# A change to a kernel

A Trainium2 kernel in raw Bass for eight cores. Each change is traced through the code before it is run; then its result is given, and at the end why.

## The inputs

From the reference program:

~~~python
kernel_name = 'mk_prb_d1_jaxref_1024_c22093'
def setup_inputs(seed: int = 0):
    np.random.seed(seed)
    _w = jnp.asarray
    def _L0_attn_setup():
        import jax, jax.numpy as jnp
        import numpy as np
        BSZ, T, DM, N = (8, 4096, 1024, 64)
        LN_EPS = 1e-05
        key = jax.random.key(seed)
        ks = jax.random.split(key, 7)
        return {'x': jax.random.normal(ks[0], (BSZ, T, DM), jnp.float32), 'log_A': jax.random.normal(ks[1], (DM, N), jnp.float32) * 0.01 - 4.0, 'B_param': jax.random.normal(ks[2], (DM, N), jnp.float32) * 0.01, 'C_param': jax.random.normal(ks[3], (DM, N), jnp.float32) * 0.01, 'D_param': jnp.ones((DM,), jnp.float32), 'log_dt': jax.random.normal(ks[4], (DM,), jnp.float32) * 0.01 - 4.0, 'ln_gamma': jnp.ones((DM,), jnp.float32), 'ln_beta': jnp.zeros((DM,), jnp.float32), 'W_out': jax.random.normal(ks[5], (DM, DM), jnp.float32) / np.sqrt(DM).astype(np.float32), 'b_out': jnp.zeros((DM,), jnp.float32)}
    _L0_attn_in = _L0_attn_setup()
    def _L0_ffn_setup():
        import jax, jax.numpy as jnp
        import numpy as np
        EMB = 1024
        FF = 4 * EMB
        def _ternary(w):
            scale = jnp.maximum(jnp.mean(jnp.abs(w)), 1e-08)
            w_t = jnp.clip(jnp.round(w / scale), -1.0, 1.0)
            return w + jax.lax.stop_gradient(w_t - w)
        key = jax.random.key(seed)
        kx, k1, k2, kb1, kb2 = jax.random.split(key, 5)
        x = jax.random.normal(kx, (4, 2048, EMB), dtype=jnp.float32)
        lim1 = 1.0 / np.sqrt(EMB)
        lim2 = 1.0 / np.sqrt(FF)
        W1 = jax.random.uniform(k1, (FF, EMB), jnp.float32, -lim1, lim1)
        b1 = jax.random.uniform(kb1, (FF,), jnp.float32, -lim1, lim1)
        W2 = jax.random.uniform(k2, (EMB, FF), jnp.float32, -lim2, lim2)
        b2 = jax.random.uniform(kb2, (EMB,), jnp.float32, -lim2, lim2)
        return {'x': x, 'W1': W1, 'b1': b1, 'W2': W2, 'b2': b2}
    _L0_ffn_in = _L0_ffn_setup()
    _d = {
        "L0_attn_x": _L0_attn_in["x"],
        "L0_attn_log_A": _L0_attn_in["log_A"],
        "L0_attn_B_param": _L0_attn_in["B_param"],
        "L0_attn_C_param": _L0_attn_in["C_param"],
        "L0_attn_D_param": _L0_attn_in["D_param"],
        "L0_attn_log_dt": _L0_attn_in["log_dt"],
        "L0_attn_ln_gamma": _L0_attn_in["ln_gamma"],
        "L0_attn_ln_beta": _L0_attn_in["ln_beta"],
        "L0_attn_W_out": _L0_attn_in["W_out"],
        "L0_attn_b_out": _L0_attn_in["b_out"],
        "L0_ffn_W1": _L0_ffn_in["W1"],
        "L0_ffn_b1": _L0_ffn_in["b1"],
        "L0_ffn_W2": _L0_ffn_in["W2"],
        "L0_ffn_b2": _L0_ffn_in["b2"],
    }
    _x0 = _d["L0_attn_x"]
    _d["L0_attn_x"] = jax.random.normal(jax.random.fold_in(jax.random.key(seed), 1), (8, 2048, 1024), dtype=_x0.dtype)
    del _x0
    return _d
~~~

## The kernel

This version passes the check below. Parts that the changes do not touch are left out, as marked.

~~~python
import math
import numpy as np
from contextlib import ExitStack
import concourse.bass as bass
import concourse.mybir as mybir
from concourse.bass_utils import run_bass_kernel_spmd
F32 = mybir.dt.float32
BF16 = mybir.dt.bfloat16
FP8 = mybir.dt.float8e4
U8 = mybir.dt.uint8
U32 = mybir.dt.uint32
AF = mybir.ActivationFunctionType
ALU = mybir.AluOpType
AX = mybir.AxisListType
T, D, NS, L, M, FF = 2048, 1024, 64, 128, 16, 4096
NU = 4
KX = 5
NKX = KX + 1
PAIRS = [(k, j) for k in range(NKX) for j in range(k + 1)]
NR = len(PAIRS)
NV = NR + NKX + 1
RW = 64
LAM0 = math.exp(-8.0)
TSn = 2048.0
EPS = 1e-5
NB, BT, NF, NP = 4, 512, 32, 16
ONE8, MINUS8 = 56.0, 184.0
NRES = 7
W1_ORDER = [7, 8, 9, 0, 10, 11, 1, 12, 13, 2, 14, 3, 4, 15, 5, 6]
W1_RANK = {p: i for i, p in enumerate(W1_ORDER)}
STREAM_SLOT = {7: 2, 8: 1, 9: 0, 10: 2, 11: 1, 12: 0, 13: 1, 14: 0, 15: 0}
STREAM_PREV = {10: 7, 11: 8, 12: 9, 13: 11, 14: 12, 15: 14}
STREAM_USE = {p: sum(1 for q in STREAM_SLOT if q < p and STREAM_SLOT[q] == STREAM_SLOT[p])
              for p in STREAM_SLOT}
NMR = 2 * NKX
CW = (NKX + 1) * NMR
RWID = 3 * 512 + 3 * 128
K_ORDER = [0, 1, NU] + list(range(2, NU))
BC_ORDER = [NU] + list(range(NU))
CUTS = [slice(0, 512), slice(512, 1024)]
RES_ORDER = [0, 1, 2, 3] + [e for q in range(2, M // 2) for e in (2 * q + 1, 2 * q)]
PRODUCTS = ["m1", "m5", "m2", "m6", "m3", "m4", "m7"]
NQ = M // 2
N_TOT2 = 74
W2_ORDER = list(range(3, NP)) + [0, 1, 2]
# ... lines 46 to 83 left out
def build_nc():
    nc = bass.Bass("TRN2", target_bir_lowering=False)
    def din(name, shape):
        return nc.dram_tensor(name, shape, F32, kind="ExternalInput")
# ... lines 88 to 102 left out
    out_t = nc.dram_tensor("out", [T, D], F32, kind="ExternalOutput")
    scr_yw = nc.dram_tensor("scr_yw", [T, D], F32)
    cur = [16512]
    def place(size):
        at = cur[0]
        cur[0] = at + (size + 31) // 32 * 32
        assert cur[0] <= 229344, cur[0]
        return at
    def at(name, cols, dt, offset):
        return nc.alloc_sbuf_tensor_at(name, [128, cols], dt, offset=offset)
# ... lines 113 to 136 left out
    p2 = [at("p2_0", 2048, F32, a_XT), at("p2_1", 2048, F32, a_R),
          at("p2_2", 2048, F32, a_XT + 8192)]
# ... lines 139 to 146 left out
    S = at("S", 8 * NR, F32, a_H1 + 30720)
# ... lines 148 to 151 left out
    PF = at("PF", (NU + 1) * 128, F32, a_H2 + 28672)
    wv = [at("wv0", M * 128, BF16, a_H2 + 24576), at("wv1", M * 128, BF16, a_R)]
    PP = [at(f"PP{i}", (NU + 1) * 128, BF16, a_R + 4096 + 1280 * i) for i in range(2)]
# ... lines 155 to 173 left out
    bs = [at("bs0", 16 * 512, FP8, a_XT + 16384), at("bs1", 16 * 512, FP8, a_XT),
          at("bs2", 16 * 512, FP8, a_XT + 8192)]
    fold = [at(f"fold{i}", 512, F32, a_XT + 28672 + 2048 * i) for i in range(2)]
    as_ = [at("as0", 16 * 128, BF16, a_R), at("as1", 16 * 128, BF16, a_R + 4096),
           at("as2", 16 * 128, BF16, a_XT + 24576)]
    w2h = w2q8.ap().rearrange("p (i j n d) -> p j n i d", i=16, j=2, n=2, d=512)
    h0t = h[0].ap().rearrange("p (k i j t) -> p k j i t", k=4, i=16, j=2, t=128)
    def h_block(e, f):
        b, tk = e // 4, e % 4
        if b == 0:
            return h[0][:, tk * 4096 + f * 128:tk * 4096 + (f + 1) * 128]
        return h[b][:, f * BT + tk * 128:f * BT + (tk + 1) * 128]
    def h_half(e, j):
        b, tk = e // 4, e % 4
        if b == 0:
            return h0t[:, tk, j, :, :]
        return h[b].ap().rearrange("p (i j k t) -> p k j i t", i=16, j=2, k=4, t=128)[:, tk, j, :, :]
    def halves_of(t_, width):
        return t_.ap().rearrange("p (i d) -> p i d", d=width)
    def a_sum_at(q):
        if q == 0:
            return [halves_of(t_, 128) for t_ in as_]
        return [halves_of(as_[2], 128), h_half(1, 0), h_half(1, 1)]
    def slot_of(e):
        return e % 4
    def slot_use(e):
        return e // 4 + 1
    mb = [at(f"mb{i}", 2048, U8, a_MB + 2048 * i) for i in range(2)]
# ... lines 202 to 204 left out
    def small(name, cols, dt=F32):
        return at(name, cols, dt, place(cols * (2 if dt == BF16 else 4)))
# ... lines 207 to 228 left out
    pX = nc.alloc_psum_tensor("pX", [128, 1024], F32)
    pQ = nc.alloc_psum_tensor("pQ", [128, 1024], F32)
    pY = nc.alloc_psum_tensor("pY", [128, 1024], F32)
    pW = nc.alloc_psum_tensor("pW", [128, 1024], F32)
# ... lines 233 to 238 left out
    def sem(name):
        return st.enter_context(nc.semaphore(name))
    def quad_banks(q):
        t0, t1 = (pW, pX) if q % 2 == 1 else (pQ, pY)
        return {"a": t0[:, 0:512], "b": t0[:, 512:1024],
                "c": t1[:, 0:512], "d": t1[:, 512:1024]}
    def products_done(q, name):
        return 7 * q + PRODUCTS.index(name) + 1
    def bc_row(t, off, n=128, width=D):
        return bass.AP(t, off, [[0, n], [1, width]])
    with st:
# ... lines 250 to 306 left out
        s_copy = sem("s_copy")
        s_xs = sem("s_xs")
        d_acc = [sem(f"d_acc{i}") for i in range(4)]
        s_fold = sem("s_fold")
        s_q1 = sem("s_q1")
        s_q2 = sem("s_q2")
        s_mm1 = sem("s_mm1")
        s_gelu = sem("s_gelu")
        s_mm2 = sem("s_mm2")
        s_ep = sem("s_ep")
        s_bias = sem("s_bias")
        s_bs = sem("s_bs")
        s_as = sem("s_as")
        s_part = sem("s_part")
        with nc.Block() as blk:
            @blk.sync
            def _(sy):
# ... lines 324 to 330 left out
                def load_x(c):
                    sy.wait_ge(s_xn, c - 3)
                    sy.dma_start(gx[c % 4][:, :],
                                 x_in.ap()[c * 128:(c + 1) * 128, :]).then_inc(d_xl[c % 4], 16)
                def load_w1_sum(p):
# ... lines 336 to 343 left out
                    else:
                        sl = STREAM_SLOT[p]
                        if p in STREAM_PREV:
                            sy.wait_ge(s_ab1, W1_RANK[STREAM_PREV[p]] + 1)
                        sy.dma_start(rw[sl][:, :], src).then_inc(d_rw[sl], 16)
                load_x(4)
                load_x(5)
# ... lines 351 to 371 left out
                def load_w2_sum(i):
                    if i < 4:
                        sy.wait_ge(s_q1, 3 + i + 1)
                    else:
                        sy.wait_ge(s_ab2, i - 3)
                    sy.dma_start(kr[i % 4][:, :],
                                 w2_in.ap()[W2_ORDER[i], :, :]).then_inc(d_kr[i % 4], 16)
                def load_w2(n):
                    if n == 0:
                        sy.wait_ge(s_mm1, NF)
                    elif n == 1:
                        sy.wait_ge(s_ssm, M)
                    elif n == 2:
                        sy.wait_ge(s_mm1, 2 * NF)
                    else:
                        sy.wait_ge(s_q2, n + 1)
                    sy.dma_start(p2[n % 3][:, :], w2_in.ap()[3 + n, :, :]).then_inc(d_p2[n % 3], 16)
                for n in (0, 1, 3, 4, 2, 5, 6, 7, 8):
                    load_w1_again(n)
# ... lines 391 to 394 left out
                for n in range(2, NP - 3):
                    load_w2(n)
                sy.wait_ge(s_q2, NP)
                sy.dma_start(bo_bc[:, :], bc_row(bout, 0)).then_inc(d_bias, 16)
                sy.dma_start(b2_bc[:, :], bc_row(b2, 0)).then_inc(d_bias, 16)
                def load_xr(e):
                    i = slot_of(e)
                    sy.dma_start(xr[i][:, :],
                                 x_in.ap()[e * 128:(e + 1) * 128, :]).then_inc(d_xy[i], 16)
                def store(e):
                    i = slot_of(e)
                    sy.dma_start(out_t.ap()[e * 128:(e + 1) * 128, :],
                                 xr[i][:, :]).then_inc(d_out[i], 16)
                def wait_store(e):
                    sy.wait_ge(d_out[slot_of(e)], 16 * slot_use(e))
                sy.wait_ge(s_bias, 1)
                sy.wait_ge(s_mm2, products_done(0, "m1"))
                load_xr(0)
                sy.wait_ge(s_mm2, products_done(0, "m5"))
                load_xr(1)
                sy.wait_ge(s_mm2, products_done(0, "m7"))
                load_xr(2)
                load_xr(3)
                for q in range(NQ - 1):
                    sy.wait_ge(s_ep, 4 * q + 3)
                    store(2 * q + 1)
                    sy.wait_ge(s_ep, 4 * q + 4)
                    store(2 * q)
                    if q + 2 < NQ:
                        wait_store(2 * q + 1)
                        load_xr(2 * q + 5)
                        wait_store(2 * q)
                        load_xr(2 * q + 4)
                sl = slice((M - 2) * 128, (M - 1) * 128)
                i = slot_of(M - 2)
                sy.wait_ge(s_ep, 4 * NQ - 3)
                sy.dma_start(out_t.ap()[sl, 512:1024], xr[i][:, 512:1024]).then_inc(d_out[i], 16)
                sy.wait_ge(s_ep, 4 * NQ - 1)
                store(M - 1)
                sy.wait_ge(s_ep, 4 * NQ)
                sy.dma_start(out_t.ap()[sl, 0:512], xr[i][:, 0:512]).then_inc(d_out[i], 16)
                for e in range(M - 4, M):
                    sy.wait_ge(d_out[slot_of(e)],
                               16 * (slot_use(e) + (1 if e == M - 2 else 0)))
            @blk.gpsimd
            def _(gp):
                gp.memset(wv[0][:, :], 0.0)
                gp.memset(wv[1][:, :], 0.0)
                gp.memset(Va[0][:, :], 0.0)
                gp.memset(Va[1][:, :], 0.0).then_inc(s_zero, 1)
                gp.dma_start(cID[:, :], cID_in.ap()).then_inc(d_cid, 16)
                gp.dma_start(sel8[0:2 * NU, :], cS_in.ap()).then_inc(d_sel, 16)
                gp.dma_start(cQ[:, :], cQ_in.ap()).then_inc(d_tab, 16)
                gp.dma_start(PF[:, :], cP_in.ap()).then_inc(d_tab, 16)
                gp.wait_ge(s_zero, 1)
                gp.dma_start(wv[0][0:NV, :], cWE_in.ap()).then_inc(d_we, 16)
                gp.dma_start(wv[1][RW:RW + NV, :], cWE_in.ap()).then_inc(d_we, 16)
                gp.wait_ge(d_x[1], 16)
                for q in range(4):
                    gp.dma_start(woT[:, q * 2048:(q + 1) * 2048],
                                 wo_in.ap()[q, :, :]).then_inc(d_wo[q // 2], 16)
                def store_yw(i):
                    gp.wait_ge(s_yWev, i + 1)
                    gp.dma_start(scr_yw.ap()[i * 128:(i + 1) * 128, :],
                                 yws[i % 2][:, :]).then_inc(d_yw[i % 2], 16)
                for i in range(M):
                    store_yw(i)
                for i in range(2):
                    gp.wait_ge(d_yw[i], 16 * 8)
                def add_projection(e):
                    i = slot_of(e)
                    gp.wait_ge(s_xs, RES_ORDER.index(e) + 1)
                    gp.dma_start(xr[i][:, :], scr_yw.ap()[e * 128:(e + 1) * 128, :],
                                 accum_op=ALU.add).then_inc(d_acc[i], 16)
                for q in range(NQ):
                    add_projection(RES_ORDER[2 * q])
                    add_projection(RES_ORDER[2 * q + 1])
            @blk.scalar
            def _(ac):
                ac.dma_start(gh[0:2 * NU, :], bass.AP(rows_in, 512, [[0, NU], [RWID, 2], [1, 512]])
# ... lines 475 to 485 left out
                def gm_evict(i):
                    k = BC_ORDER[i]
                    ac.wait_ge(s_bc, i + 1)
                    ps = pW if i % 2 == 0 else pY
                    ac.activation(gm[k][:, :], ps[:, :], AF.Copy, bias=0.0,
                                  scale=1.0).then_inc(s_gm, 1)
                def sqrt1(g):
                    ac.wait_ge(s_var, g + 1)
                    ac.activation(sd.ap().unsqueeze(2)[:, 2 * g:2 * g + 2, :],
                                  mv3[:, 2 * g:2 * g + 2, 1:2], AF.Sqrt,
                                  bias=cst[:, 2:3]).then_inc(s_sq1, 1)
                def sqrt2(g):
                    ac.wait_ge(s_rs, g + 1)
                    ac.activation(sd2[:, 2 * g:2 * g + 2], y2[:, 2 * g:2 * g + 2], AF.Sqrt,
                                  bias=cst[:, 2:3]).then_inc(s_sq2, 1)
                def normalise(c):
                    ac.wait_ge(s_rs, c // 2 + 1)
                    if c >= 4:
                        ac.wait_ge(s_Q, c - 3)
                    ac.activation(xn[c % 4][:, :], gx[c % 4][:, :], AF.Identity,
                                  bias=sb[:, c:c + 1],
                                  scale=rstd[:, c:c + 1]).then_inc(s_xn, 1)
                def xT_evict(c):
                    ac.wait_ge(s_T, c + 1)
                    if c == 8:
                        ac.wait_ge(s_ab1, W1_RANK[10] + 1)
                    if c == 12:
                        ac.wait_ge(s_ab1, W1_RANK[13] + 1)
                    ac.activation(xT[:, c * 1024:(c + 1) * 1024], xbank[c % 2],
                                  AF.Copy, bias=0.0, scale=1.0).then_inc(s_xTev, 1)
                def VT_evict(c):
                    ac.wait_ge(s_vtr, c + 1)
                    if c >= 2:
                        ac.wait_ge(s_ssm, c - 1)
                    ac.activation(VTs[c % 2][:, :], vbank[:, 0:512], AF.Copy,
                                  bias=0.0, scale=1.0).then_inc(s_vt, 1)
# ... lines 522 to 538 left out
                def yT_evict(i):
                    ac.wait_ge(s_ssm, i + 1)
                    if i >= 2:
                        ac.wait_ge(s_wout, i - 1)
                    ac.activation(yT[i % 2][:, :], pY[:, :], AF.Copy,
                                  bias=0.0, scale=1.0).then_inc(s_yTev, 1)
                def yW_evict(i):
                    ac.wait_ge(s_wout, i + 1)
                    if i >= 2:
                        ac.wait_ge(d_yw[i % 2], 16 * (i // 2))
                    ac.activation(yws[i % 2][:, :], pO[i][:, :], AF.Copy,
                                  bias=0.0, scale=1.0).then_inc(s_yWev, 1)
# ... lines 551 to 598 left out
                def gelu(b, f):
                    n = b * NF + f
                    ac.wait_ge(s_mm1, n + 1)
                    if b == 0:
                        dst = h0t[:, :, f % 2, f // 2, :]
                        src = pA[n % 8].rearrange("p (k t) -> p k t", k=4)
                    else:
                        dst = h[b][:, f * BT:(f + 1) * BT]
                        src = pA[n % 8]
                    ac.activation(dst, src, AF.Gelu,
                                  bias=b1s[:, f:f + 1]).then_inc(s_gelu, 1)
                def abs2(i):
                    ac.wait_ge(d_kr[i % 4], 16 * (i // 4 + 2))
                    if i < 13:
                        dst = kr[i % 4]
                    else:
                        ac.wait_ge(s_ab2, i)
                        dst = junk
                    ac.activation(dst[:, :], kr[i % 4][:, :], AF.Abs,
                                  accum_out=ab2[:, i:i + 1]).then_inc(s_ab2, 1)
# ... lines 619 to 622 left out
                        if done < NP and b * NF + f == 24 + 3 * done:
                            abs2(done)
                            done += 1
                def copy_partial(q, i, name, bank):
                    ac.wait_ge(s_mm2, products_done(q, name))
                    ac.activation(fold[i][:, :], quad_banks(q)[bank], AF.Copy, bias=0.0,
                                  scale=1.0).then_inc(s_copy, 1)
                def scale_residual(e):
                    i = slot_of(e)
                    ac.wait_ge(d_xy[i], 16 * slot_use(e))
                    ac.activation(xr[i][:, :], xr[i][:, :], AF.Identity, bias=sb[:, e:e + 1],
                                  scale=sa[:, e:e + 1]).then_inc(s_xs, 1)
                for q in range(NQ):
                    if q == 1:
                        scale_residual(2)
                        scale_residual(3)
                    if q >= 1:
                        ac.wait_ge(s_fold, q)
                    copy_partial(q, 0, "m5", "a")
                    copy_partial(q, 1, "m2", "b")
                    if q == 0:
                        scale_residual(0)
                        scale_residual(1)
                    elif q + 1 < NQ:
                        scale_residual(2 * q + 3)
                        scale_residual(2 * q + 2)
            @blk.vector
            def _(dv):
                dv.memset(cst[:, 0:1], 0.0)
# ... lines 652 to 657 left out
                def stats(c):
                    if c < 4:
                        dv.wait_ge(d_x[c], 16)
                    else:
                        dv.wait_ge(d_xl[c % 4], 16 * (c // 4))
                    dv.bn_stats(bns[:, c * 12:c * 12 + 6], gx[c % 4][:, 0:512])
                    dv.bn_stats(bns[:, c * 12 + 6:c * 12 + 12], gx[c % 4][:, 512:1024])
                def aggregate(g):
                    dv.bn_aggr(mv[:, 4 * g:4 * g + 2], bns[:, 24 * g:24 * g + 12])
                    dv.bn_aggr(mv[:, 4 * g + 2:4 * g + 4],
                               bns[:, 24 * g + 12:24 * g + 24]).then_inc(s_var, 1)
                def stats_pair(g):
                    stats(2 * g)
                    stats(2 * g + 1)
                    dv.drain()
                    aggregate(g)
# ... lines 674 to 687 left out
                def finish_pair2(g):
                    cs = slice(2 * g, 2 * g + 2)
                    dv.wait_ge(s_sq2, g + 1)
                    dv.reciprocal(rstd2[:, cs], sd2[:, cs])
                    dv.drain()
                def power(k):
                    dv.tensor_tensor(wk[k][:, :], wk[k - 1][:, :], lG[:, :],
                                     ALU.mult).then_inc(s_w, 1)
# ... lines 696 to 742 left out
                def make_V(c):
                    dv.wait_ge(s_Q, c)
                    if c == 1:
                        dv.tensor_copy(S3[:, :, :], q3).then_inc(s_S, 1)
                    else:
                        dv.tensor_tensor(S3[:, :, :], S3[:, :, :], q3, ALU.add).then_inc(s_S, 1)
                    dv.drain()
                    if c >= 2:
                        dv.wait_ge(s_vtr, c - 1)
                    dv.tensor_tensor(v3[c % 2][:, :, 0:NR], S3[:, :, :], m3[:, :, :],
                                     ALU.mult).then_inc(s_vm, 1)
# ... lines 754 to 796 left out
                def set_threshold(src, o):
                    dv.tensor_scalar(thr[:, o:o + 1], src, 1.0 / (FF * D), 1e-8,
                                     ALU.mult, ALU.max)
                    dv.drain()
                    dv.tensor_scalar(thr[:, o + 1:o + 2], thr[:, o:o + 1], 0.5, None, ALU.mult)
                    dv.tensor_scalar(thr[:, o + 2:o + 3], thr[:, o:o + 1], -0.5, None, ALU.mult)
                    dv.drain()
                def quant(src, dst8, dstw, p, o, done):
                    cs = slice(p * 2048, (p + 1) * 2048)
                    ws = slice(p * 512, (p + 1) * 512)
                    dv.tensor_scalar(mb[p % 2][:, :], src[:, :], thr[:, o + 2:o + 3], MINUS8,
                                     ALU.is_lt, ALU.mult)
                    dv.tensor_scalar(dst8[:, cs], src[:, :], thr[:, o + 1:o + 2], ONE8,
                                     ALU.is_gt, ALU.mult)
                    dv.drain()
                    dv.tensor_tensor(dstw[:, ws], dstw[:, ws], mbw[p % 2],
                                     ALU.bitwise_or).then_inc(done, 1)
                dv.wait_ge(s_ab1, NP)
                dv.tensor_reduce(tot[:, 0:1], ab1[:, :], AX.X, ALU.add).then_inc(s_tot1, 1)
                dv.wait_ge(s_sc, 1)
                set_threshold(pQ[:, 0:1], 0)
                for p in range(NP):
# ... lines 819 to 826 left out
                    quant(src, w1qu, w1qw, p, 0, s_q1)
                dv.wait_ge(s_ab2, NP)
                dv.tensor_reduce(tot[:, 1:2], ab2[:, :], AX.X, ALU.add).then_inc(s_tot2, 1)
                dv.wait_ge(s_sc, 2)
                dv.tensor_copy(tot[:, 2:3], pA[(N_TOT2 + 4) % 8][:, 0:1]).then_inc(s_thr2, 1)
                dv.drain()
                set_threshold(tot[:, 2:3], 4)
                for p in range(NP):
# ... lines 835 to 840 left out
                    quant(src, w2qu, w2qw, p, 4, s_q2)
                def b_sum(dst, in0, in1, op, part, parts):
                    c = 16 // parts
                    cs = slice(part * c, (part + 1) * c)
                    return dv.tensor_tensor(dst[:, cs, :], in0[:, cs, :], in1[:, cs, :], op, saturate=False)
                bs3 = [halves_of(bs[i], 512) for i in range(3)]
                def prep(e):
                    i = slot_of(e)
                    dv.wait_ge(d_acc[i], 16 * slot_use(e))
                    dv.tensor_tensor(xr[i][:, :], xr[i][:, :], bo_bc[:, :], ALU.add)
                def a_sum_1(q):
                    dv.tensor_tensor(a_sum_at(q)[0], h_half(2 * q, 0), h_half(2 * q + 1, 1),
                                     ALU.add).then_inc(s_as, 1)
                def a_sum_2(q):
                    dv.tensor_tensor(a_sum_at(q)[1], h_half(2 * q, 0), h_half(2 * q, 1),
                                     ALU.add).then_inc(s_as, 1)
                def a_sum_3(q):
                    dv.tensor_tensor(a_sum_at(q)[2], h_half(2 * q + 1, 0), h_half(2 * q + 1, 1),
                                     ALU.add).then_inc(s_as, 1)
                def a_differences(q):
                    dv.tensor_tensor(h_half(2 * q + 1, 0), h_half(2 * q + 1, 0),
                                     h_half(2 * q, 0), ALU.subtract).then_inc(s_as, 1)
                    dv.tensor_tensor(h_half(2 * q, 1), h_half(2 * q, 1),
                                     h_half(2 * q + 1, 1), ALU.subtract).then_inc(s_as, 1)
                def quad(q):
                    i1, i2 = slot_of(2 * q), slot_of(2 * q + 1)
                    lo, hi = CUTS
                    bank = quad_banks(q)
                    x11, x12 = xr[i1][:, lo], xr[i1][:, hi]
                    x21, x22 = xr[i2][:, lo], xr[i2][:, hi]
                    dv.wait_ge(s_copy, 2 * q + 2)
                    dv.tensor_tensor(fold[0][:, :], fold[0][:, :], fold[1][:, :], ALU.add)
                    dv.drain()
                    dv.tensor_tensor(fold[1][:, :], bank["c"], fold[0][:, :],
                                     ALU.subtract).then_inc(s_part, 1)
                    if q + 1 < NQ:
                        a_sum_1(q + 1)
                        if q == 0:
                            dv.wait_ge(s_mm2, products_done(0, "m6"))
                        a_sum_2(q + 1)
                        if q > 0:
                            a_sum_3(q + 1)
                            a_differences(q + 1)
                    prep(2 * q)
                    prep(2 * q + 1)
                    dv.drain()
                    dv.tensor_tensor(x11, x11, fold[0][:, :], ALU.subtract)
                    dv.tensor_tensor(x22, x22, fold[1][:, :], ALU.add).then_inc(s_fold, 1)
                    dv.drain()
                    dv.wait_ge(s_mm2, products_done(q, "m3"))
                    dv.tensor_tensor(x12, x12, bank["a"], ALU.add).then_inc(s_ep, 1)
                    dv.tensor_tensor(x22, x22, bank["a"], ALU.add)
                    dv.drain()
                    dv.tensor_tensor(x22, x22, bank["d"], ALU.add).then_inc(s_ep, 1)
                    dv.wait_ge(s_mm2, products_done(q, "m4"))
                    if q == 0:
                        a_sum_3(1)
                        a_differences(1)
                    dv.tensor_tensor(x21, x21, bank["b"], ALU.add).then_inc(s_ep, 1)
                    dv.tensor_tensor(x11, x11, bank["b"], ALU.add)
                    dv.drain()
                    dv.wait_ge(s_mm2, products_done(q, "m7"))
                    dv.tensor_tensor(x11, x11, bank["c"], ALU.add).then_inc(s_ep, 1)
                dv.drain()
                dv.wait_ge(s_mm1, 3 * NF)
                b_sum(bs3[0], w2h[:, 0, 0, :, :], w2h[:, 1, 1, :, :], ALU.add, 0,
                      1).then_inc(s_bs, 1)
                dv.wait_ge(d_bias, 32)
                dv.tensor_tensor(bo_bc[:, :], bo_bc[:, :], b2_bc[:, :], ALU.add).then_inc(s_bias, 1)
                b_sum(bs3[1], w2h[:, 0, 0, :, :], w2h[:, 0, 1, :, :], ALU.add, 0,
                      1).then_inc(s_bs, 1)
                b_sum(bs3[2], w2h[:, 1, 0, :, :], w2h[:, 1, 1, :, :], ALU.add, 0,
                      1).then_inc(s_bs, 1)
                dv.drain()
                a_sum_1(0)
                a_sum_2(0)
                b_sum(w2h[:, 0, 1, :, :], w2h[:, 0, 1, :, :], w2h[:, 1, 1, :, :], ALU.subtract,
                      0, 1).then_inc(s_bs, 1)
                dv.wait_ge(s_mm1, 4 * NF)
                a_sum_3(0)
                a_differences(0)
                b_sum(w2h[:, 1, 0, :, :], w2h[:, 1, 0, :, :], w2h[:, 0, 0, :, :], ALU.subtract,
                      0, 1).then_inc(s_bs, 1)
                for q in range(NQ):
                    quad(q)
            @blk.tensor
            def _(te):
                def bc_pair(ps, k):
                    for hf in range(2):
                        r = 2 * k + hf
                        inst = te.matmul(ps[:, hf * 512:(hf + 1) * 512],
                                         sel8[0:2 * NU, r * 128:(r + 1) * 128], mrg[0:2 * NU, :],
                                         start=True, stop=True)
                    inst.then_inc(s_bc, 1)
                def transpose_x(c):
                    te.wait_ge(s_xn, c + 1)
                    if c >= 2:
                        te.wait_ge(s_xTev, c - 1)
                    for b in range(8):
                        inst = te.transpose(xbank[c % 2][:, b * 128:(b + 1) * 128],
                                            xn[c % 4][:, b * 128:(b + 1) * 128], cID[:, :])
                    inst.then_inc(s_T, 1)
                def chunk_Q(c):
                    te.wait_ge(s_u, c + 1)
                    if c >= 1:
                        te.wait_ge(s_S, c)
                    for b in range(8):
                        inst = te.matmul(pQ[:, b * NR:(b + 1) * NR],
                                         xn[c % 4][:, b * 128:(b + 1) * 128], cQs[c % 2][:, :],
                                         start=True, stop=True)
                    inst.then_inc(s_Q, 1)
                def transpose_V(c):
                    te.wait_ge(s_vm, c + 1)
                    if c >= 1:
                        te.wait_ge(s_vt, c)
                    for i in range(4):
                        inst = te.transpose(vbank[:, i * 128:(i + 1) * 128],
                                            Va[c % 2][:, i * 128:(i + 1) * 128], cID[:, :])
                    inst.then_inc(s_vtr, 1)
                def ssm_local(c):
                    te.wait_ge(s_u, c + 1)
                    if c >= 1:
                        te.wait_ge(s_yTev, c)
                    for hb in range(2):
                        for k in K_ORDER:
                            for b in range(4 * hb, 4 * hb + 4):
                                bs = slice(b * 128, (b + 1) * 128)
                                te.matmul(pY[:, bs], u[c % 2][k][:, bs],
                                          PP[c % 2][:, k * 128:(k + 1) * 128],
                                          start=(k == 0 and b == 4 * hb), stop=False)
                def ssm_state(c):
                    te.wait_ge(s_vt, c + 1)
                    for b in range(8):
                        inst = te.matmul(pY[:, b * 128:(b + 1) * 128],
                                         VTs[c % 2][:, (b // 2) * 128:(b // 2 + 1) * 128],
                                         wv[b % 2][:, c * 128:(c + 1) * 128],
                                         start=False, stop=(b % 4 == 3))
                    inst.then_inc(s_ssm, 1)
# ... lines 979 to 1003 left out
                def moment(k):
                    te.wait_ge(s_w, k + 1)
                    inst = te.matmul(pQ[0:NMR, 512:1024], cC[:, k * NMR:(k + 1) * NMR],
                                     wk[k][:, :], start=(k == 0), stop=(k == NKX - 1))
                    if k == NKX - 1:
                        inst.then_inc(s_mrow, 1)
                def moment_columns():
                    te.wait_ge(s_mev, 1)
                    mom = pQ[:, 0:8 * NKX].rearrange("p (k h j) -> p j k h", h=2, j=4)
                    for j in range(4):
                        inst = te.matmul(mom[:, j, :, :], mrow[0:NMR, j * 128:(j + 1) * 128],
                                         cC[0:NMR, NKX * NMR:CW], start=True, stop=True)
                    inst.then_inc(s_mom, 1)
# ... lines 1017 to 1059 left out
                te.matmul(pQ[:, 0:1], onesf[:, :], tot[:, 0:1],
                          start=True, stop=True).then_inc(s_sc, 1)
                wout(M - 1)
                def mm1(b, f):
                    n = b * NF + f
                    if b == 0:
                        te.wait_ge(s_q1, f // 2 + 1)
                    if n == 1:
                        te.wait_ge(s_vt, M)
                    if n == 2:
                        te.wait_ge(s_yTev, M)
                    if n == 4:
                        te.wait_ge(s_yWev, M - 1)
                    if n == 6:
                        te.wait_ge(s_yWev, M)
                    if n >= 8:
                        te.wait_ge(s_gelu, n - 7)
                    if n == N_TOT2:
                        te.wait_ge(s_gelu, n - 3)
                        te.wait_ge(s_tot2, 1)
                        te.matmul(pA[(n + 4) % 8][:, 0:1], onesf[:, :], tot[:, 1:2],
                                  start=True, stop=True).then_inc(s_sc, 1)
                    if n == N_TOT2 + 4:
                        te.wait_ge(s_thr2, 1)
                    x3 = xT[:, b * 4096:(b + 1) * 4096].rearrange("p (c k t) -> p k c t", c=4, k=8)
                    for k in range(8):
                        inst = te.matmul(pA[n % 8],
                                         w1q8[:, f * 1024 + k * 128:f * 1024 + (k + 1) * 128],
                                         x3[:, k, :, :], start=(k == 0), stop=(k == 7))
                    inst.then_inc(s_mm1, 1)
                def product(ps, a, b, onto=False):
                    for i in range(16):
                        inst = te.matmul(ps, a[:, i, :], b[:, i, :],
                                         start=(i == 0 and not onto), stop=(i == 15),
                                         skip_group_check=onto)
                    inst.then_inc(s_mm2, 1)
                def quad(q):
                    bank = quad_banks(q)
                    t1, t2 = 2 * q, 2 * q + 1
                    n_as = 5 * q
                    a_sum = a_sum_at(q)
                    if q == 0:
                        te.wait_ge(s_gelu, 3 * NF + 28)
                    elif q == 1:
                        te.wait_ge(s_gelu, NB * NF)
                    else:
                        te.wait_ge(s_ep, 4 * (q - 1))
                    if q == 0:
                        te.wait_ge(s_bs, 3)
                    te.wait_ge(s_as, n_as + 1)
                    product(bank["c"], a_sum[0], halves_of(bs[0], 512))
                    te.wait_ge(s_as, n_as + 2)
                    product(bank["a"], a_sum[1], w2h[:, 1, 1, :, :])
                    te.wait_ge(s_as, n_as + 3)
                    product(bank["b"], a_sum[2], w2h[:, 0, 0, :, :])
                    te.wait_ge(s_as, n_as + 4)
                    product(bank["d"], h_half(t2, 0), halves_of(bs[1], 512))
                    te.wait_ge(s_copy, 2 * q + 1)
                    if q == 0:
                        te.wait_ge(s_bs, 4)
                    product(bank["a"], h_half(t1, 0), w2h[:, 0, 1, :, :], onto=True)
                    te.wait_ge(s_copy, 2 * q + 2)
                    if q == 0:
                        te.wait_ge(s_bs, 5)
                    product(bank["b"], h_half(t2, 1), w2h[:, 1, 0, :, :], onto=True)
                    te.wait_ge(s_as, n_as + 5)
                    te.wait_ge(s_part, q + 1)
                    product(bank["c"], h_half(t1, 1), halves_of(bs[2], 512), onto=True)
                for b in range(NB):
                    for f in range(NF):
                        mm1(b, f)
# ... lines 1131 to 1137 left out
    def halves(a):
        return a.reshape(2, 512, NS).transpose(0, 2, 1).reshape(128, 512)
    def cols(a):
        return a.reshape(8, 128).T
# ... lines 1142 to 1176 left out
~~~

## The check

Each version is built for the chip and then run in the instruction-level simulator with its race detector on. The run must end, and the outputs must be finite and agree with the reference within bounds. A version can fail by a data race, a semaphore race, a deadlock, NaN or inf, wrong values, a read of memory that it has not written, or a refusal by the build. The simulator fills memory that was never written with NaN and refuses most reads of bytes that still belong to an earlier tile.

## Change 1, to the kernel above

~~~diff
--- before.py
+++ after.py
@@ -38,8 +38,7 @@
 K_ORDER = [0, 1, NU] + list(range(2, NU))
 BC_ORDER = [NU] + list(range(NU))
 CUTS = [slice(0, 512), slice(512, 1024)]
-RES_ORDER = [0, 1, 2, 3] + [e for q in range(2, M // 2) for e in (2 * q + 1, 2 * q)]
-PRODUCTS = ["m1", "m5", "m2", "m6", "m3", "m4", "m7"]
+PRODUCTS = ["p1", "p5", "p6", "p2", "p7", "p3", "p4"]
 NQ = M // 2
 N_TOT2 = 74
 W2_ORDER = list(range(3, NP)) + [0, 1, 2]
@@ -193,7 +192,7 @@
     def a_sum_at(q):
         if q == 0:
             return [halves_of(t_, 128) for t_ in as_]
-        return [halves_of(as_[2], 128), h_half(1, 0), h_half(1, 1)]
+        return [h_half(1, 0), halves_of(as_[2], 128), h_half(1, 1)]
     def slot_of(e):
         return e % 4
     def slot_use(e):
@@ -316,8 +315,9 @@
         s_ep = sem("s_ep")
         s_bias = sem("s_bias")
         s_bs = sem("s_bs")
-        s_as = sem("s_as")
-        s_part = sem("s_part")
+        s_a1, s_a2, s_a3, s_a4 = (sem(f"s_a{i}") for i in range(1, 5))
+        s_u4 = sem("s_u4")
+        s_u7 = sem("s_u7")
         with nc.Block() as blk:
             @blk.sync
             def _(sy):
@@ -408,34 +408,35 @@
                 def wait_store(e):
                     sy.wait_ge(d_out[slot_of(e)], 16 * slot_use(e))
                 sy.wait_ge(s_bias, 1)
-                sy.wait_ge(s_mm2, products_done(0, "m1"))
+                sy.wait_ge(s_mm2, products_done(0, "p5"))
                 load_xr(0)
-                sy.wait_ge(s_mm2, products_done(0, "m5"))
+                sy.wait_ge(s_mm2, products_done(0, "p6"))
+                sy.wait_ge(s_a4, 1)
                 load_xr(1)
-                sy.wait_ge(s_mm2, products_done(0, "m7"))
+                sy.wait_ge(s_mm2, products_done(0, "p2"))
                 load_xr(2)
                 load_xr(3)
                 for q in range(NQ - 1):
                     sy.wait_ge(s_ep, 4 * q + 3)
+                    store(2 * q)
+                    sy.wait_ge(s_ep, 4 * q + 4)
                     store(2 * q + 1)
-                    sy.wait_ge(s_ep, 4 * q + 4)
-                    store(2 * q)
                     if q + 2 < NQ:
+                        wait_store(2 * q)
+                        load_xr(2 * q + 4)
                         wait_store(2 * q + 1)
                         load_xr(2 * q + 5)
-                        wait_store(2 * q)
-                        load_xr(2 * q + 4)
-                sl = slice((M - 2) * 128, (M - 1) * 128)
-                i = slot_of(M - 2)
-                sy.wait_ge(s_ep, 4 * NQ - 3)
+                sl = slice((M - 1) * 128, M * 128)
+                i = slot_of(M - 1)
+                sy.wait_ge(s_ep, 4 * NQ - 2)
                 sy.dma_start(out_t.ap()[sl, 512:1024], xr[i][:, 512:1024]).then_inc(d_out[i], 16)
                 sy.wait_ge(s_ep, 4 * NQ - 1)
-                store(M - 1)
+                store(M - 2)
                 sy.wait_ge(s_ep, 4 * NQ)
                 sy.dma_start(out_t.ap()[sl, 0:512], xr[i][:, 0:512]).then_inc(d_out[i], 16)
                 for e in range(M - 4, M):
                     sy.wait_ge(d_out[slot_of(e)],
-                               16 * (slot_use(e) + (1 if e == M - 2 else 0)))
+                               16 * (slot_use(e) + (1 if e == M - 1 else 0)))
             @blk.gpsimd
             def _(gp):
                 gp.memset(wv[0][:, :], 0.0)
@@ -463,12 +464,11 @@
                     gp.wait_ge(d_yw[i], 16 * 8)
                 def add_projection(e):
                     i = slot_of(e)
-                    gp.wait_ge(s_xs, RES_ORDER.index(e) + 1)
+                    gp.wait_ge(s_xs, e + 1)
                     gp.dma_start(xr[i][:, :], scr_yw.ap()[e * 128:(e + 1) * 128, :],
                                  accum_op=ALU.add).then_inc(d_acc[i], 16)
-                for q in range(NQ):
-                    add_projection(RES_ORDER[2 * q])
-                    add_projection(RES_ORDER[2 * q + 1])
+                for e in range(M):
+                    add_projection(e)
             @blk.scalar
             def _(ac):
                 ac.dma_start(gh[0:2 * NU, :], bass.AP(rows_in, 512, [[0, NU], [RWID, 2], [1, 512]])
@@ -623,9 +623,11 @@
                         if done < NP and b * NF + f == 24 + 3 * done:
                             abs2(done)
                             done += 1
-                def copy_partial(q, i, name, bank):
-                    ac.wait_ge(s_mm2, products_done(q, name))
-                    ac.activation(fold[i][:, :], quad_banks(q)[bank], AF.Copy, bias=0.0,
+                def copy_p1_of(q):
+                    ac.wait_ge(s_mm2, products_done(q, "p1"))
+                    if q >= 1:
+                        ac.wait_ge(s_fold, q)
+                    ac.activation(fold[0][:, :], quad_banks(q)["a"], AF.Copy, bias=0.0,
                                   scale=1.0).then_inc(s_copy, 1)
                 def scale_residual(e):
                     i = slot_of(e)
@@ -633,19 +635,15 @@
                     ac.activation(xr[i][:, :], xr[i][:, :], AF.Identity, bias=sb[:, e:e + 1],
                                   scale=sa[:, e:e + 1]).then_inc(s_xs, 1)
                 for q in range(NQ):
-                    if q == 1:
-                        scale_residual(2)
-                        scale_residual(3)
-                    if q >= 1:
-                        ac.wait_ge(s_fold, q)
-                    copy_partial(q, 0, "m5", "a")
-                    copy_partial(q, 1, "m2", "b")
+                    copy_p1_of(q)
                     if q == 0:
                         scale_residual(0)
                         scale_residual(1)
+                        scale_residual(2)
+                        scale_residual(3)
                     elif q + 1 < NQ:
+                        scale_residual(2 * q + 2)
                         scale_residual(2 * q + 3)
-                        scale_residual(2 * q + 2)
             @blk.vector
             def _(dv):
                 dv.memset(cst[:, 0:1], 0.0)
@@ -849,78 +847,83 @@
                     dv.wait_ge(d_acc[i], 16 * slot_use(e))
                     dv.tensor_tensor(xr[i][:, :], xr[i][:, :], bo_bc[:, :], ALU.add)
                 def a_sum_1(q):
-                    dv.tensor_tensor(a_sum_at(q)[0], h_half(2 * q, 0), h_half(2 * q + 1, 1),
-                                     ALU.add).then_inc(s_as, 1)
+                    dv.tensor_tensor(a_sum_at(q)[0], h_half(2 * q + 1, 0), h_half(2 * q + 1, 1),
+                                     ALU.add).then_inc(s_a1, 1)
                 def a_sum_2(q):
-                    dv.tensor_tensor(a_sum_at(q)[1], h_half(2 * q, 0), h_half(2 * q, 1),
-                                     ALU.add).then_inc(s_as, 1)
+                    dv.drain()
+                    dv.tensor_tensor(a_sum_at(q)[1], a_sum_at(q)[0], h_half(2 * q, 0),
+                                     ALU.subtract).then_inc(s_a2, 1)
                 def a_sum_3(q):
-                    dv.tensor_tensor(a_sum_at(q)[2], h_half(2 * q + 1, 0), h_half(2 * q + 1, 1),
-                                     ALU.add).then_inc(s_as, 1)
-                def a_differences(q):
-                    dv.tensor_tensor(h_half(2 * q + 1, 0), h_half(2 * q + 1, 0),
-                                     h_half(2 * q, 0), ALU.subtract).then_inc(s_as, 1)
-                    dv.tensor_tensor(h_half(2 * q, 1), h_half(2 * q, 1),
-                                     h_half(2 * q + 1, 1), ALU.subtract).then_inc(s_as, 1)
+                    dv.tensor_tensor(h_half(2 * q + 1, 0), h_half(2 * q, 0), h_half(2 * q + 1, 0),
+                                     ALU.subtract).then_inc(s_a3, 1)
+                def a_sum_4(q):
+                    dv.drain()
+                    dv.tensor_tensor(a_sum_at(q)[2], h_half(2 * q, 1), a_sum_at(q)[1],
+                                     ALU.subtract).then_inc(s_a4, 1)
                 def quad(q):
                     i1, i2 = slot_of(2 * q), slot_of(2 * q + 1)
                     lo, hi = CUTS
                     bank = quad_banks(q)
                     x11, x12 = xr[i1][:, lo], xr[i1][:, hi]
                     x21, x22 = xr[i2][:, lo], xr[i2][:, hi]
-                    dv.wait_ge(s_copy, 2 * q + 2)
-                    dv.tensor_tensor(fold[0][:, :], fold[0][:, :], fold[1][:, :], ALU.add)
-                    dv.drain()
-                    dv.tensor_tensor(fold[1][:, :], bank["c"], fold[0][:, :],
-                                     ALU.subtract).then_inc(s_part, 1)
-                    if q + 1 < NQ:
+                    def residual():
+                        prep(2 * q)
+                        prep(2 * q + 1)
+                        dv.drain()
+                        dv.tensor_tensor(x21, x21, fold[0][:, :], ALU.add)
+                        dv.tensor_tensor(x12, x12, fold[0][:, :], ALU.add).then_inc(s_fold, 1)
+                        dv.wait_ge(s_mm2, products_done(q, "p2"))
+                        dv.tensor_tensor(x11, x11, bank["a"], ALU.add).then_inc(s_ep, 1)
+                    dv.wait_ge(s_copy, q + 1)
+                    dv.wait_ge(s_mm2, products_done(q, "p6"))
+                    dv.tensor_tensor(fold[0][:, :], fold[0][:, :], bank["b"], ALU.add)
+                    dv.drain()
+                    dv.tensor_tensor(fold[1][:, :], fold[0][:, :], bank["d"],
+                                     ALU.add).then_inc(s_u4, 1)
+                    if 0 < q < NQ - 1:
                         a_sum_1(q + 1)
-                        if q == 0:
-                            dv.wait_ge(s_mm2, products_done(0, "m6"))
                         a_sum_2(q + 1)
-                        if q > 0:
-                            a_sum_3(q + 1)
-                            a_differences(q + 1)
-                    prep(2 * q)
-                    prep(2 * q + 1)
-                    dv.drain()
-                    dv.tensor_tensor(x11, x11, fold[0][:, :], ALU.subtract)
-                    dv.tensor_tensor(x22, x22, fold[1][:, :], ALU.add).then_inc(s_fold, 1)
-                    dv.drain()
-                    dv.wait_ge(s_mm2, products_done(q, "m3"))
-                    dv.tensor_tensor(x12, x12, bank["a"], ALU.add).then_inc(s_ep, 1)
-                    dv.tensor_tensor(x22, x22, bank["a"], ALU.add)
-                    dv.drain()
-                    dv.tensor_tensor(x22, x22, bank["d"], ALU.add).then_inc(s_ep, 1)
-                    dv.wait_ge(s_mm2, products_done(q, "m4"))
+                        a_sum_3(q + 1)
+                    if q in (0, NQ - 1):
+                        residual()
+                    dv.drain()
+                    dv.wait_ge(s_mm2, products_done(q, "p7"))
+                    dv.tensor_tensor(fold[1][:, :], fold[1][:, :], bank["c"],
+                                     ALU.add).then_inc(s_u7, 1)
                     if q == 0:
+                        a_sum_1(1)
+                        dv.drain()
                         a_sum_3(1)
-                        a_differences(1)
-                    dv.tensor_tensor(x21, x21, bank["b"], ALU.add).then_inc(s_ep, 1)
-                    dv.tensor_tensor(x11, x11, bank["b"], ALU.add)
-                    dv.drain()
-                    dv.wait_ge(s_mm2, products_done(q, "m7"))
-                    dv.tensor_tensor(x11, x11, bank["c"], ALU.add).then_inc(s_ep, 1)
+                    if 0 < q < NQ - 1:
+                        residual()
+                    dv.drain()
+                    dv.tensor_tensor(x22, x22, fold[1][:, :], ALU.add).then_inc(s_ep, 1)
+                    dv.wait_ge(s_mm2, products_done(q, "p3"))
+                    if q == 0:
+                        a_sum_2(1)
+                    dv.tensor_tensor(x12, x12, bank["d"], ALU.add).then_inc(s_ep, 1)
+                    if 0 < q < NQ - 1:
+                        a_sum_4(q + 1)
+                    dv.wait_ge(s_mm2, products_done(q, "p4"))
+                    dv.tensor_tensor(x21, x21, bank["c"], ALU.add).then_inc(s_ep, 1)
+                    if q == 0:
+                        a_sum_4(1)
                 dv.drain()
                 dv.wait_ge(s_mm1, 3 * NF)
-                b_sum(bs3[0], w2h[:, 0, 0, :, :], w2h[:, 1, 1, :, :], ALU.add, 0,
+                b_sum(bs3[0], w2h[:, 0, 1, :, :], w2h[:, 0, 0, :, :], ALU.subtract, 0,
                       1).then_inc(s_bs, 1)
                 dv.wait_ge(d_bias, 32)
                 dv.tensor_tensor(bo_bc[:, :], bo_bc[:, :], b2_bc[:, :], ALU.add).then_inc(s_bias, 1)
-                b_sum(bs3[1], w2h[:, 0, 0, :, :], w2h[:, 0, 1, :, :], ALU.add, 0,
-                      1).then_inc(s_bs, 1)
-                b_sum(bs3[2], w2h[:, 1, 0, :, :], w2h[:, 1, 1, :, :], ALU.add, 0,
-                      1).then_inc(s_bs, 1)
                 dv.drain()
                 a_sum_1(0)
                 a_sum_2(0)
-                b_sum(w2h[:, 0, 1, :, :], w2h[:, 0, 1, :, :], w2h[:, 1, 1, :, :], ALU.subtract,
+                a_sum_3(0)
+                b_sum(bs3[1], w2h[:, 1, 1, :, :], bs3[0], ALU.subtract, 0, 1).then_inc(s_bs, 1)
+                b_sum(w2h[:, 0, 1, :, :], w2h[:, 1, 1, :, :], w2h[:, 0, 1, :, :], ALU.subtract,
                       0, 1).then_inc(s_bs, 1)
                 dv.wait_ge(s_mm1, 4 * NF)
-                a_sum_3(0)
-                a_differences(0)
-                b_sum(w2h[:, 1, 0, :, :], w2h[:, 1, 0, :, :], w2h[:, 0, 0, :, :], ALU.subtract,
-                      0, 1).then_inc(s_bs, 1)
+                a_sum_4(0)
+                b_sum(bs3[2], w2h[:, 1, 0, :, :], bs3[1], ALU.subtract, 0, 1).then_inc(s_bs, 1)
                 for q in range(NQ):
                     quad(q)
             @blk.tensor
@@ -1096,35 +1099,36 @@
                 def quad(q):
                     bank = quad_banks(q)
                     t1, t2 = 2 * q, 2 * q + 1
-                    n_as = 5 * q
                     a_sum = a_sum_at(q)
                     if q == 0:
                         te.wait_ge(s_gelu, 3 * NF + 28)
+                        te.wait_ge(s_q2, NP)
                     elif q == 1:
                         te.wait_ge(s_gelu, NB * NF)
                     else:
                         te.wait_ge(s_ep, 4 * (q - 1))
+                    product(bank["a"], h_half(t1, 0), w2h[:, 0, 0, :, :])
+                    if q == 0:
+                        te.wait_ge(s_bs, 1)
+                    te.wait_ge(s_a1, q + 1)
+                    product(bank["d"], a_sum[0], halves_of(bs[0], 512))
+                    if q == 0:
+                        te.wait_ge(s_bs, 2)
+                    te.wait_ge(s_a2, q + 1)
+                    product(bank["b"], a_sum[1], halves_of(bs[1], 512))
+                    te.wait_ge(s_copy, q + 1)
+                    product(bank["a"], h_half(t1, 1), w2h[:, 1, 0, :, :], onto=True)
                     if q == 0:
                         te.wait_ge(s_bs, 3)
-                    te.wait_ge(s_as, n_as + 1)
-                    product(bank["c"], a_sum[0], halves_of(bs[0], 512))
-                    te.wait_ge(s_as, n_as + 2)
-                    product(bank["a"], a_sum[1], w2h[:, 1, 1, :, :])
-                    te.wait_ge(s_as, n_as + 3)
-                    product(bank["b"], a_sum[2], w2h[:, 0, 0, :, :])
-                    te.wait_ge(s_as, n_as + 4)
-                    product(bank["d"], h_half(t2, 0), halves_of(bs[1], 512))
-                    te.wait_ge(s_copy, 2 * q + 1)
+                    te.wait_ge(s_a3, q + 1)
+                    product(bank["c"], h_half(t2, 0), w2h[:, 0, 1, :, :])
+                    te.wait_ge(s_a4, q + 1)
+                    te.wait_ge(s_u4, q + 1)
+                    product(bank["d"], a_sum[2], w2h[:, 1, 1, :, :], onto=True)
                     if q == 0:
                         te.wait_ge(s_bs, 4)
-                    product(bank["a"], h_half(t1, 0), w2h[:, 0, 1, :, :], onto=True)
-                    te.wait_ge(s_copy, 2 * q + 2)
-                    if q == 0:
-                        te.wait_ge(s_bs, 5)
-                    product(bank["b"], h_half(t2, 1), w2h[:, 1, 0, :, :], onto=True)
-                    te.wait_ge(s_as, n_as + 5)
-                    te.wait_ge(s_part, q + 1)
-                    product(bank["c"], h_half(t1, 1), halves_of(bs[2], 512), onto=True)
+                    te.wait_ge(s_u7, q + 1)
+                    product(bank["c"], h_half(t2, 1), halves_of(bs[2], 512), onto=True)
                 for b in range(NB):
                     for f in range(NF):
                         mm1(b, f)
~~~

### Trace

1. Hunks in diff order.
- `RES_ORDER` goes; `PRODUCTS` becomes p1, p5, p6, p2, p7, p3, p4.
- `a_sum_at(q>0)` becomes `[h_half(1,0), as_[2], h_half(1,1)]`.
- `s_as`, `s_part` are replaced by `s_a1..s_a4`, `s_u4`, `s_u7`.
- sync: new waits before `load_xr(0..3)`; store order 2q then 2q+1; the split tail moves to tile 15.
- gpsimd: accumulating DMAs in order e = 0..15.
- scalar: one copy per quad (bank a into `fold[0]`); scale order 0..15.
- vector: new sums S1..S4, T1..T4, new `residual()` and epilogue.
- tensor: new product order and banks.

2. Algebra. `w2h[:, j, n]` is B with K half j and column half n. The code forms S1=A21+A22, S2=S1-A11, S3=A11-A21, S4=A12-S2; T1=B12-B11, T2=B22-T1, T3=B22-B12, and `bs3[2]` = B21-T2 = -T4. Then x11 gets bank a = P1+P2. x12 gets fold0 (P1+P6) plus bank d (P5+P3). x21 gets fold0 plus bank c (P7 plus the sign-flipped P4). x22 gets fold1 = P1+P6+P5+P7. This is Winograd's form with the right signs. The T values are integers of size at most 4, so FP8 holds them; the S sums round once more in bf16, as sums of the same scale. The values close.

3. Are T buffers ordered? T1 to `bs[0]`, drain, S1..S3(0), T2 to `bs[1]`, T3 in place over B12 after T1 read it. `a_sum_4(0)` starts with a drain, so T4 reads a landed T2. `s_bs` goes 1, 2, 3, 4; TensorE waits 1 before p5, 2 before p6, 3 before p7, 4 before p4. p1 reads B11 after `te.wait_ge(s_q2, NP)`. Closed.

4. PSUM, q=0: a, b = pQ halves, c, d = pY halves. p1 starts a, p5 d, p6 b. p2 accumulates onto a after `s_copy` 1. p7 starts c while VectorE reads d for `s_u4`: different banks. p3 onto d waits `s_u4` 1; p4 onto c waits `s_u7` 1. VectorE reads b after p6, a after p2, c after p7, d after p3, c after p4. q=1 uses pW, pX after gelu 128; q=2 waits `s_ep` 4, the last bank read of quad 0; q=7 waits `s_ep` 24, the end of quad 5. The bank list `pA` is left out; the q=0 gelu wait of 124 is unchanged and the same four banks are opened under it. The Trainium skill's PSUM page says a first matmul clears only its own bank's bits, and each product pair has a bank to itself. No collision.

5. S buffers from q to q+1. q=0: S1 in `as_[0]`, S2 in `as_[1]`, S4 in `as_[2]`, S3 in `h_half(1,0)`. S1(1) overwrites `h_half(1,0)` after the p7(0) wait; S2(1) overwrites `as_[2]` after p3(0); S4(1) overwrites `h_half(1,1)` after p4(0). Quad 1: S1(2), S2(2) follow the p6(1) wait; S4(2) follows p3(1). Quad 6 makes the sums of 7 the same way; quad 7 makes none. `a_sum_2` and `a_sum_4` drain first. Closed.

6. Same-engine reads. fold0 is drained before fold1 forms; a drain precedes the fold1 addition and the x22 addition; prep is drained before x21, x12, x11. x12's second addition follows that later drain. Scalar's next write of fold0 waits `s_fold` q, raised on x12, after x21 on the same queue. Closed.

7. Counts. Each quad raises `s_ep` by four: x11, x22, x12, x21. `store(2q)` at 4q+3 covers x11 and x12; `store(2q+1)` at 4q+4 covers the rest. Tail: x22 of tile 15 at 30, tile 14 at 31, x21 at 32. `d_out[3]` ends at 16*5 = 80, as awaited. Scales run 0-3, 4-5, ..., 14-15, matching `s_xs` e+1.

8. Deadlock? p4(0) needs `s_u7`, which needs `residual()` of quad 0, hence `d_acc[0]`, `d_acc[1]`. Those need loads after p5 and p6 plus `s_a4` 1, all ahead of p4. Scales 2, 3 need p2, which needs only the copy already made. Quad 1 needs tiles 2, 3, already scaled; tiles 4, 5 follow the stores of quad 0. No cycle.

9. The residual loads and what they overwrite. The placement of `xr` is left out, so overlaps must come from printed waits. Before: `load_xr(0)` waited for m1, the reader of `as_[0]` and `bs[0]`; `load_xr(1)` waited for m5, whose disposable operand is `as_[1]` (B22 stays). Both are 4096 bytes, the size of an xr tile (1024 F32). So xr[1] appears to lie over `as_[1]` at a_R+4096, and xr[0] most naturally over `as_[0]` at a_R. The new wait `sy.wait_ge(s_a4, 1)` before `load_xr(1)` fits: S2 in `as_[1]` now has a VectorE reader, `a_sum_4(0)`, besides p6.

10. Does `as_[0]` get the same care? S1(0) in `as_[0]` has two readers: p5 and `a_sum_2(0)`, which reads `a_sum_at(0)[0]`. `load_xr(0)` waits `s_bias` 1 and p5 done. `s_bias` is raised before `a_sum_1(0)`. p5 waits gelu 124, `s_q2`, `s_bs` 1 and `s_a1` 1, all raised no later than S1. The increment `s_a2` 1 is awaited only before p6. So no chain leads from `a_sum_2(0)`'s read to the DMA's write of xr[0]. In time the read is usually long over, since VectorE makes the sums while later mm1 work runs, but no semaphore states it. If xr[0] covers `as_[0]`, this is a write-after-read race.

11. `load_xr(2)`, `load_xr(3)` move from m7 (last) to p2 (fourth). m7 was the reader of `bs[2]`; now `bs[2]` is read by p4, after p2. If those xr tiles cover `bs[2]`, the loads race as well; the unseen placement decides, and the old wait may have been only for pacing.

12. Weighing. Algebra, banks, counts and drains close. The remaining faults are of one kind: the residual DMA against a VectorE read of `as_[0]` without an `s_a2` wait, and less surely the earlier loads of tiles 2 and 3. Forecast: a data race on xr[0]/`as_[0]`. Should xr[0] lie elsewhere, the version passes, the riskiest access being p3 onto bank d, closed by the `s_u4` wait.

Verdict before the run: it fails with a data race (chance of passing: 36 in 100).

### Result

The version failed with a data race.

~~~text
RaceCondition: Single-core race (core 0)
WRITE(xr0_131) without proper synchronization with prior op READ(as0_142) which is DVE instruction #375, but this WRITE is only synchronized with DVE instructions through #374. The current op is SDMA packets on HWDGE queue of SP (qSPDynamicHW) engines 0,1,2,3,4,5,6,7,8,9,10,11,12,13,14,15 (#75 on engine 0).
Prior Instruction I-1720 : DVE TensorTensor out=[dt.bfloat16@as1_143_set:[[2048, 128], [1, 2048]]] in=[dt.bfloat16@as0_142_set:[[2048, 128], [1, 2048]], dt.bfloat16@h0_45_set:[[16384, 128], [256, 16], [1, 128]]] op=AluOpType.subtract  update:S[s_a2]++1
Current Instruction I-309 :  SP DMACopy out=[dt.float32@xr0_131_set:[[1024, 128], [1, 1024]]] in=[dt.float32@x_set:[[1024, 128], [1, 1024]]] queue=qSPDynamicHW mode=Copy oob_is_err=True cce_op=AluOpType.bypass single_packet=False ant_dge_precooked=True  update:S[d_xy0]+=16
~~~

## Trying a fix

Step 10 found this fault: `WRITE(xr0_131)` is the DMA of `load_xr(0)`, and `READ(as0_142)`, DVE instruction #375, is `a_sum_2(0)`, whose own increment is `s_a2`. The p5 wait orders that DMA only through DVE #374. A wait for `s_a2` 1 before the load supplies the missing edge.

~~~diff
--- before.py
+++ after.py
@@ -410,4 +410,5 @@
                 sy.wait_ge(s_bias, 1)
                 sy.wait_ge(s_mm2, products_done(0, "p5"))
+                sy.wait_ge(s_a2, 1)
                 load_xr(0)
                 sy.wait_ge(s_mm2, products_done(0, "p6"))
~~~

The `s_a2` increment belongs to the reading instruction, so both readers of `as_[0]` precede the DMA. It needs no residual load and p6 already depends on it, so no cycle arises. Tiles 2 and 3 remain the risk: their placement is unseen, though `bs[2]` is read in every quad and is thus an unlikely home for them. Rounding of the chained bf16 sums is a smaller risk. A pass is likely. Chance of passing: 84 in 100.

The patched version passed the check.

The run confirms that ordering `load_xr(0)` behind `a_sum_2(0)` clears the reported race, and that the loads of tiles 2 and 3 after p2 pass; the patched version was not run on a chip. The patch cures the fault. It gives up only the overlap of that load with the S2 subtraction. Moving the load behind the p6 wait would also order it, since p6 waits for `s_a2`, but it would hold the load for one more product.

## Why change 1 failed

A buffer may be overwritten by a DMA only when every reader of it is ordered before the DMA, on each engine that reads it. The Trainium overview says that the engines synchronise only through semaphores. Before the change m1 was the only reader of `as_[0]`, since `a_sum_2` then read only h, so the wait for m1 sufficed. On a chip the DMA could overwrite S1 under the read; whether it does is a matter of timing.

The trace in hindsight. The forecast of a data race was right. Step 10 decided it: `a_sum_2(0)` is a second reader of `as_[0]`, and "no semaphore states it". The message also settles the placement that steps 9 and 10 inferred: `xr0` does cover `as0`.

Step 11's doubt, that the loads of tiles 2 and 3 "race as well" if they cover `bs[2]`, is not borne out: the patched version keeps both loads after p2 and passes.

Step 8's "all ahead of p4" holds on a recount: p5 is second, p6 third, p4 seventh, and VectorE raises `s_a4` 1 before its `quad(0)`. One clause of step 10 is false: of p5's waits it says "all raised no later than S1", but gelu 124 is raised by ScalarE, and nothing orders it before S1, whose last wait for TensorE is `s_mm1` at 96. What the argument needs still holds: none of those counts is raised by or after `a_sum_2(0)`'s read on VectorE, so none orders the DMA behind it.

To carry over. When a change makes one engine derive a second operand from a scratch buffer that a matmul also reads, check that a DMA reusing those bytes is ordered behind both readers, directly or through a chain of waits, not just behind the matmul.
